# A change to a kernel

A Trainium2 kernel in raw Bass. Each change is traced through the code before it is run; then its result is given, and at the end why.

## The kernel

This version passes the check below. Parts that the changes do not touch are left out, as marked.

~~~python
from contextlib import ExitStack
import concourse.bass as bass
from concourse import mybir
F32 = mybir.dt.float32
BF16 = mybir.dt.bfloat16
I32 = mybir.dt.int32
ALU = mybir.AluOpType
ACT = mybir.ActivationFunctionType
AX = mybir.AxisListType
P = 128
N = 3125
C = 256
NT = (N + P - 1) // P
E_REAL = 53125
ET = (E_REAL + P - 1) // P
H, D = 4, 64
NREL = 64
MD = 32
NS = ET + NT - 1
SC = 4
SP_ = NS // SC
G = 4
NG = NS // G
UN = 10
RG = 5
# ... lines 26 to 32 stand in the diff
        self.eng, self.sem, self.base, self.n, self.per = eng, sem, base, 0, per
    def __call__(self, ins):
        ins.then_inc(self.sem, 1)
        self.n += 1
        self.eng.wait_ge(self.sem, self.base + self.n)
    def close(self):
        assert self.per is None or self.n == self.per, (self.n, self.per)
def wait(eng, sem, count):
    if isinstance(count, int) and count <= 0:
        return
    eng.wait_ge(sem, count)
# ... lines 44 to 46 left out
def load_values(nc, engine, ap, high):
    return nc.values_load_multi_w_load_instructions(ap, engines=(engine,), min_val=0, max_val=high,
                                                    skip_runtime_bounds_check_because="the step list holds node blocks only")[1]
def phase_project(nc, sem, T, d):
    s_ld, s_x, s_id, s_one, s_v, s_sq, s_a, s_p = (sem("pj_" + n) for n in
        ("loads", "x", "iota", "constants", "vector", "variance", "deviation", "pool"))
    s_xn, s_t, s_tc, s_mm, s_r, s_e, s_vb, s_k, s_qf, s_q3, s_kvb, s_ctx = (sem("pj_" + n) for n in
# ... lines 54 to 56 left out
    X, W, WQM, rstd, nmr = T["X"], T["W"], T["WQM"], T["rstd"], T["nmr"]
# ... lines 58 to 60 left out
    with nc.Block() as block:
        @block.sync
        def _(sp):
# ... lines 64 to 81 left out
        def _(pool):
# ... lines 83 to 98 left out
        def _(v):
# ... lines 100 to 103 left out
            q(v.tensor_copy(T["iota_f"][:, :], T["iota_i"][:, :]))
            q(v.tensor_copy(T["iota_p"][:, :], T["iota_pi"][:, :]))
            q(v.tensor_copy(T["mask"][:, :], T["node_i"][:, :]))
            q(v.tensor_scalar(T["mask"][:, :], T["mask"][:, :], float(N), None, ALU.is_lt))
            v.tensor_scalar(T["ident"][:, :], T["iota_f"][:, :], T["iota_p"][:, 0:1], None, ALU.is_equal).then_inc(s_one, 1)
# ... lines 109 to 125 left out
            q(v.tensor_copy(T["bias"][:, 0:512], ps_n[:, 0, 0, :]))
            q(v.tensor_copy(T["bias"][:, 512:768], ps_n[:, 0, 1, 0:256]))
            q(v.tensor_scalar(T["bias"][:, 0:C], T["bias"][:, 0:C], 0.125, None, ALU.mult))
# ... lines 129 to 133 left out
                q(v.tensor_copy(vb[:, h, :, P:P + 1], T["onesr"][:, 0:2].unsqueeze(2)))
# ... lines 135 to 144 left out
                v.tensor_tensor(kvb[:, h, 0:C], ps_n[:, h, 0, C:2 * C], T["bias"][:, C:2 * C], ALU.add).then_inc(s_kvb, 1)
                v.wait_ge(s_e, i + 1)
                v.tensor_tensor(kvb[:, h, C:2 * C], ps_n[:, h, 1, 0:C], T["bias"][:, 2 * C:3 * C], ALU.add).then_inc(s_kvb, 1)
                v.scalar_tensor_tensor(out=T["QT"][:, :, i * P:(i + 1) * P], in0=ps_n[:, h, 2, C:2 * C].rearrange("p (a c) -> p a c", a=2),
                                       scalar=0.0, in1=ex[:, h, C:2 * C].rearrange("p (a c) -> p a c", a=2), op0=ALU.max, op1=ALU.add).then_inc(s_v, 1)
# ... lines 150 to 163 left out
        def _(a):
# ... lines 165 to 186 left out
        def _(pe):
# ... lines 188 to 197 left out
            def turn(i, h):
                pe.wait_ge(s_xn, i + 1)
                wait(pe, s_tc, i)
                pe.transpose(ps_t[:, 0, :], xnb[:, i % 3, 0:P], T["ident"][:, :])
                pe.transpose(ps_t[:, 1, :], xnb[:, i % 3, P:C], T["ident"][:, :]).then_inc(s_t, 1)
# ... lines 203 to 232 left out
def phase_steps(nc, sem, T, d):
    s_ld, s_v, s_io, s_pe, s_cp, s_g, s_st, s_rdy, s_tr, s_ev = (sem("st_" + n) for n in
        ("loads", "vector", "iota", "products", "copied", "gathered", "stored", "ready", "transposed", "evac"))
    EI, rows, DL = T["EI"], T["rows"], T["DL"]
    with nc.Block() as block:
        @block.sync
        def _(sp):
            sp.dma_start(T["last_i"][0:1, :], d["edges"][:, P - 1:P].rearrange("t a -> a t"), allow_slow_non_contiguous=True).then_inc(s_ld, 16)
            sp.wait_ge(s_rdy, 2)
            for c in range(SC):
                sp.dma_start(d["dl_rows"][c * SP_:(c + 1) * SP_, :], rows[0:SP_, 0, c, :]).then_inc(s_st, 16)
                sp.dma_start(d["ty_rows"][c * SP_:(c + 1) * SP_, :], rows[0:SP_, 1, c, :]).then_inc(s_st, 16)
            sp.wait_ge(s_st, 2 * SC * 16)
        @block.gpsimd
        def _(pool):
            pool.iota(T["t_i"][0:1, :], [[1, ET]], base=0, channel_multiplier=0).then_inc(s_io, 1)
            pool.iota(T["s_i"][:, :], [[SP_, SC]], base=0, channel_multiplier=1).then_inc(s_io, 1)
            pool.wait_ge(s_cp, 1)
            for c in range(SC):
                pool.indirect_dma_start(EI[0:SP_, c, :], None, d["edges"], bass.IndirectOffsetOnAxis(ap=T["tI"][0:SP_, c:c + 1], axis=0)).then_inc(s_g, 16)
        @block.vector
        def _(v):
# ... lines 255 to 296 left out
        def _(pe):
            pe.wait_ge(s_rdy, 1)
            pe.matmul(T["ps_a"][:, 0:ET], T["onesr"][0:1, :], T["st"][0:1, :], start=True, stop=True).then_inc(s_pe, 1)
            pe.wait_ge(s_v, 12)
            for c in range(SC):
                m = pe.transpose(T["ps_a"][0:1, c * SP_:(c + 1) * SP_], T["bS"][0:SP_, c:c + 1], T["ident"][0:SP_, 0:SP_])
            m.then_inc(s_pe, 1)
            pe.wait_ge(s_rdy, 2)
            for c in range(SC):
                pe.transpose(T["ps_a"][:, c * SP_:(c + 1) * SP_], T["srow"][0:SP_, c, :], T["ident"][0:SP_, 0:SP_])
                m = pe.transpose(T["ps_b"][:, c * SP_:(c + 1) * SP_], DL[0:SP_, c, :], T["ident"][0:SP_, 0:SP_])
            m.then_inc(s_pe, 1)
# ... lines 309 to 319 left out
def gather_rows(pool, table, ixs, rows, s_ix, s_g):
    def group(j, u):
        pool.wait_ge(s_ix, UN * j + u + 1)
        pool.nop(nofuse=True)
        for k in range(G):
            c0 = ((u % RG) * G + k) * C
# ... lines 326 to 330 left out
def phase_scores(nc, sem, T, d):
    s_bc = [sem(f"sc_rows{h}") for h in range(2)]
    s_g = [[sem(f"sc_gathered{h}{k}") for k in range(G)] for h in range(RG)]
    s_ix, s_oh, s_q, s_ku, s_pr, s_done, s_ld, s_rel = (sem("sc_" + n) for n in
        ("indices", "onehots", "products", "modified", "multiplied", "reduced", "loads", "relations"))
    with nc.Block() as block:
        @block.sync
        def _(sp):
            sp.dma_start(T["rel"][:, :], d["g_rel_w"]).then_inc(s_ld, 16)
            def group(j, u):
                g, h = UN * j + u, u % 2
                wait(sp, s_oh, 2 * g - 2)
                sp.dma_start(T["dlb"][:, h, :], d["dl_rows"][bass.ds(g * G, G), :].rearrange("s e -> (s e)").unsqueeze(0).broadcast_to([P, G * P])).then_inc(s_bc[h], 16)
                sp.dma_start(T["tyb"][:, h, :], d["ty_rows"][bass.ds(g * G, G), :].rearrange("s e -> (s e)").unsqueeze(0).broadcast_to([NREL, G * P])).then_inc(s_bc[h], 16)
            each_group(sp, group)
        @block.scalar
        def _(a):
            each_group(a, lambda j, u: feed_group(a, T, T["ixs"], s_ix, s_ku, UN * j + u, u))
        @block.gpsimd
        def _(pool):
            gather_rows(pool, d["ktab"], T["ixs"], T["KG"], s_ix, s_g)
        @block.tensor
        def _(pe):
            pe.wait_ge(s_rel, 6)
            def group(j, u):
# ... lines 356 to 358 left out
                at = load_values(nc, mybir.EngineType.PE, T["qRow"][0:1, bass.ds(g * G, G)], (NT - 1) * 3 * C)
# ... lines 360 to 369 left out
        def _(v):
# ... lines 371 to 378 left out
            def onehots(j, u):
# ... lines 380 to 425 left out
def phase_softmax_weights(nc, sem, T, d):
    s_v, s_pe, s_in, s_lr, s_e, s_c, s_x, s_ev = (sem("sm_" + n) for n in
# ... lines 428 to 431 left out
    def flat(t):
# ... lines 433 to 435 left out
    with nc.Block() as block:
        @block.tensor
        def _(pe):
# ... lines 439 to 458 left out
        def _(a):
            a.wait_ge(s_in, 1)
            a.activation(ST[0:R, :, :], ST[0:R, :, :], ACT.Exp).then_inc(s_x, 1)
        @block.vector
        def _(v):
# ... lines 464 to 497 left out
def phase_aggregate(nc, sem, T, d):
    s_g = [[sem(f"ag_gathered{h}{k}") for k in range(G)] for h in range(RG)]
    s_ix, s_oh, s_w, s_wc, s_o, s_acc = (sem("ag_" + n) for n in ("indices", "onehots", "weighted", "weights", "products", "added"))
    A = C + H
    WV = T["WV"]
    with nc.Block() as block:
        @block.scalar
        def _(a):
            def group(j, u):
                g, h = UN * j + u, u % 2
                feed_group(a, T, T["ixv"], s_ix, s_w, g, u)
                wait(a, s_o, (g - 1) * G)
                a.copy(WV[:, h, :, C:A], T["S"][:, bass.ds(g * G * H, G * H)].rearrange("p (k h) -> p k h", h=H)).then_inc(s_wc, 1)
            each_group(a, group)
        @block.gpsimd
        def _(pool):
            gather_rows(pool, d["vtab"], T["ixv"], T["VG"], s_ix, s_g)
        @block.tensor
        def _(pe):
            def group(j, u):
                g, h = UN * j + u, u % 2
                pe.wait_ge(s_oh, (g + 1) * G)
                pe.wait_ge(s_w, g + 1)
                pe.wait_ge(s_wc, g + 1)
                wait(pe, s_acc, (g - 1) * G + 1)
                for k in range(G):
                    pe.matmul(T["ps_o"][:, h * G + k, 0:A], T["PM"][:, h, k, :], WV[:, h, k, :], start=True, stop=True).then_inc(s_o, 1)
            each_group(pe, group)
        @block.vector
        def _(v):
            v.memset(T["ACC"][:, :], 0.0).then_inc(s_acc, 1)
            def weigh(j, u):
                g, h = UN * j + u, u % 2
                wait(v, s_o, (g - 1) * G)
                for k in range(G):
                    v.tensor_scalar(T["PM"][:, h, k, :], T["iota_f"][:, :], T["DC"][:, bass.ds(g * G + k, 1)], None, ALU.is_equal).then_inc(s_oh, 1)
                for k in range(G):
                    v.wait_ge(s_g[u % RG][k], landed(j, u))
                v.tensor_tensor(WV[:, h, :, 0:C].rearrange("p k (x d) -> p k x d", d=D),
                                T["VG"][:, (u % RG) * G * C:(u % RG + 1) * G * C].rearrange("p (k x d) -> p k x d", d=D, x=H),
                                T["S"][:, bass.ds(g * G * H, G * H)].rearrange("p (k x) -> p k x", x=H).unsqueeze(3).broadcast_to([P, G, H, D]), ALU.mult).then_inc(s_w, 1)
            def add(j, u):
                g, h = UN * j + u, u % 2
                at = load_values(nc, mybir.EngineType.DVE, T["aRow"][0:1, bass.ds(g * G, G)], (NT - 1) * A)
                for k in range(G):
                    v.wait_ge(s_o, g * G + k + 1)
                    v.wait_ge(s_acc, g * G + k + 1)
                    acc = T["ACC"][:, bass.ds(at[k], A)]
                    v.tensor_tensor(acc, acc, T["ps_o"][:, h * G + k, 0:A], ALU.add).then_inc(s_acc, 1)
            weigh(0, 0)
            for u in range(1, UN):
                weigh(0, u)
                add(0, u - 1)
            with v.Fori(1, NG // UN, 1) as j:
                weigh(j, 0)
                add(j - 1, UN - 1)
                for u in range(1, UN):
                    weigh(j, u)
# ... lines 556 to 565 stand in the diff
    X, rstd, nmr, QT, ACC, Y, VB = (T[n] for n in ("X", "rstd", "nmr", "QT", "ACC", "Y", "VB"))
    ps_t2, ps_y, mT = T["ps_t2"], T["ps_y"], T["mT"]
    CH = [(n0, min(512, NT * P - n0)) for n0 in range(0, NT * P, 512)]
    acc3 = ACC[:, :].rearrange("p (t a) -> p t a", a=A)
    def chunk(t, c):
        return t[:, c * CT_:(c + 1) * CT_, :]
    def over_chunk(row):
        return row.unsqueeze(1).broadcast_to([P, CT_, C])
    with nc.Block() as block:
        @block.sync
        def _(sp):
            sp.dma_start(T["WP"][:, :, :], d["m_WprojT"].rearrange("(k p) n -> p k n", p=P)).then_inc(s_ld, 16)
            for c in range(NC_):
                sp.dma_start(chunk(VB, c), d["vtab"][c * CT_ * P:(c + 1) * CT_ * P, :].rearrange("(t p) c -> p t c", p=P)).then_inc(s_vt, 16)
            for n in ("gamma", "beta"):
                sp.dma_start(T[n][:, :], d["g_" + n].rearrange("(a n) -> a n", a=1).broadcast_to([P, C])).then_inc(s_ld, 16)
            for j, n in enumerate(("g_bo", "m_bproj")):
                sp.dma_start(T["bias2"][:, j, :], d[n].rearrange("(a n) -> a n", a=1).broadcast_to([P, C])).then_inc(s_ld, 16)
# ... lines 584 to 589 stand in the diff
            pool.iota(T["rank_i"][:, :], [[-1, NEXP]], base=NEXP, channel_multiplier=0).then_inc(s_i, 1)
            pool.iota(T["bd_e"][:, :], [[1, P]], base=0, channel_multiplier=0).then_inc(s_i, 1)
            pool.wait_ge(s_ld, 16 * 8)
            pool.tensor_tensor(T["bias2"][:, 1, :], T["bias2"][:, 1, :], T["beta"][:, :], ALU.add).then_inc(s_i, 1)
            pool.wait_ge(s_i, 4)
            for c in range(NC_):
                pool.wait_ge(s_xn, (c + 1) * CT_)
                pool.tensor_tensor(chunk(Y, c), chunk(Y, c), over_chunk(T["bias2"][:, 0, :]), ALU.add).then_inc(s_pb, 1)
                pool.tensor_tensor(chunk(X, c), chunk(X, c), over_chunk(T["bias2"][:, 1, :]), ALU.add).then_inc(s_pb, 1)
            for c in range(NC_):
                pool.wait_ge(s_yn, (c + 1) * CT_)
                pool.tensor_tensor(chunk(Y, c), chunk(Y, c), over_chunk(T["gamma"][:, :]), ALU.mult).then_inc(s_yg, 1)
        @block.vector
        def _(v):
            q = Seq(v, s_v)
            v.wait_ge(s_i, 3)
            q(v.tensor_copy(T["rank"][:, :], T["rank_i"][:, :]))
# ... lines 607 to 609 left out
            for a in range(2):
                q(v.tensor_scalar(T["KS"][:, a, :], T["BD"][:, :], T["CTX"][:, a, P:P + 1], None, ALU.mult))
                v.tensor_tensor(T["CB"][:, a, :], T["CTX"][:, a, 0:P], T["BD"][:, :], ALU.mult).then_inc(s_c, 1)
# ... lines 613 to 615 left out
            v.tensor_copy(T["M"][:, :, :], T["ps_s2"][:, :].rearrange("p (a c) -> p a c", a=2)).then_inc(s_m, 1)
# ... lines 617 to 626 left out
            def messages(c):
# ... lines 628 to 650 left out
            def inverse_deviation(k):
# ... lines 652 to 660 left out
                v.tensor_scalar(nmr[:, :], nmr[:, :], -1.0, None, ALU.mult).then_inc(s_sq, 1)
            inverse_deviation(1)
            v.wait_ge(s_q, NT)
            for c in range(NC_):
                v.wait_ge(s_yg, c + 1)
                q(v.tensor_tensor(chunk(X, c), chunk(X, c), chunk(Y, c), ALU.add))
                for t in range(c * CT_, (c + 1) * CT_):
                    v.bn_stats(T["stats2"][:, t, :], X[:, t, :]).then_inc(s_v, 1)
                q.n += CT_
            inverse_deviation(2)
            v.wait_ge(s_sq, 4)
            for i in range(NT):
                v.tensor_scalar(Y[:, i, :], X[:, i, :], rstd[:, i:i + 1], nmr[:, i:i + 1], ALU.mult, ALU.add).then_inc(s_xf, 1)
            v.wait_ge(s_gl, NT)
            LG, mx, eq = T["LG"], T["mx"], T["eq"]
            b3 = lambda t: t[:, :].unsqueeze(2).broadcast_to([P, NT, NEXP])
            q(v.tensor_tensor(LG[:, :, :], T["ps_s2"][:, 0:NT * NEXP].rearrange("p (t e) -> p t e", e=NEXP),
                              T["gb"][:, :].unsqueeze(1).broadcast_to([P, NT, NEXP]), ALU.add))
            q(v.tensor_reduce(mx[:, :], LG[:, :, :], AX.X, ALU.max))
            v.tensor_tensor(LG[:, :, :], LG[:, :, :], b3(mx), ALU.subtract).then_inc(s_sq, 1)
            v.wait_ge(s_a, 3)
# ... lines 682 to 697 stand in the diff
            for i in range(NT):
                a.activation(Y[:, i, :], X[:, i, :], ACT.Identity, scale=rstd[:, i:i + 1], bias=nmr[:, i:i + 1]).then_inc(s_xn, 1)
            for i in range(NT):
                a.wait_ge(s_t, i + 1)
                wait(a, s_y, i - 1)
                a.copy(mT[:, i % 2, :, :], ps_t2[:, i % 2, 0:C].rearrange("p (k n) -> p k n", k=2)).then_inc(s_tc, 1)
            a.wait_ge(s_sq, 1)
            a.activation(rstd[:, :], rstd[:, :], ACT.Sqrt).then_inc(s_a, 1)
            a.wait_ge(s_sq, 2)
            for i in range(NT):
                a.activation(Y[:, i, :], Y[:, i, :], ACT.Identity, scale=rstd[:, i:i + 1], bias=nmr[:, i:i + 1]).then_inc(s_yn, 1)
            a.wait_ge(s_sq, 3)
# ... lines 710 to 716 stand in the diff
        def _(pe):
            pe.wait_ge(s_c, 2)
            for a in range(2):
                m = pe.transpose(T["ps_s2"][:, a * P:(a + 1) * P], T["CB"][:, a, :], T["ident"][:, :])
            m.then_inc(s_pe, 1)
            pe.wait_ge(s_ld, 16 * 8)
            pe.wait_ge(s_ct, 1)
            for a in range(2):
                m = pe.matmul(T["ps_s2"][:, a * C:(a + 1) * C], T["CT"][:, a, :], T["WP"][:, a, :], start=True, stop=True)
            m.then_inc(s_pe, 1)
            for j, (a, n0, w) in enumerate([(a, n0, w) for a in range(2) for n0, w in CH]):
                wait(pe, s_ra, j - 1)
                pe.matmul(T["ps_d"][:, j % 2, 0:w], T["KS"][:, a, :], QT[:, a, n0:n0 + w], start=True, stop=True).then_inc(s_nd, 1)
            pe.wait_ge(s_m, 1)
            pe.wait_ge(s_ra, 2 * len(CH))
            def turn(n, rows):
                for k in range(2):
                    m = pe.transpose(ps_t2[:, n % 2, k * P:(k + 1) * P], rows[:, k * P:(k + 1) * P], T["ident"][:, :])
                m.then_inc(s_t, 1)
            def turn_messages(i):
                pe.wait_ge(s_ms, i // CT_ + 1)
                wait(pe, s_tc, i - 1)
                turn(i, acc3[:, i, 0:C])
            turn_messages(0)
            for i in range(NT):
                if i + 1 < NT:
                    turn_messages(i + 1)
                pe.wait_ge(s_tc, i + 1)
                wait(pe, s_q, i - 2)
# ... lines 746 to 748 left out
                    m = pe.matmul(ps_y[:, i % 3, C:2 * C], QT[:, k, i * P:(i + 1) * P], T["M"][:, k, :], start=(k == 0), stop=(k == 1))
                m.then_inc(s_y, 1)
            def turn_normed(i):
                pe.wait_ge(s_xf, i + 1)
                pe.wait_ge(s_tc, NT + i - 1)
                turn(i, Y[:, i, :])
            turn_normed(0)
            for i in range(NT):
                if i + 1 < NT:
# ... lines 758 to 856 stand in the diff
    d["ktab"] = nc.dram_tensor("ktab", (NT * P, C), F32).ap()
# ... lines 858 to 863 stand in the diff
        T = {}
        def sbuf(stack, spec):
            for n, (shape, dt) in spec.items():
                T[n] = stack.enter_context(nc.sbuf_tensor(n, list(shape), dt))
# ... lines 868 to 877 stand in the diff
                sbuf(ph, {"W": ((P, 2, 5 * C), F32), "WQM": ((P, 2, C), F32), "brow": ((1, 3 * C), F32), "qe": ((P, 2), F32),
                          "qbc": ((P, 2, P), F32), "bias": ((P, 3 * C), F32), "stats": ((P, NT, 6), F32), "qf": ((P, 2, C), F32), "mv": ((P, NT, 2), F32),
                          "xnb": ((P, 3, C), F32), "xnT": ((P, 2, 2, P), F32), "kvb": ((P, 2, 2 * C), F32),
                          "ex": ((P, 2, 2 * C), F32), "kb": ((P, 2, C), F32), "vb": ((P, 2, 2, P + 1), F32), "mask": ((P, NT), F32),
                          "iota_i": ((P, P), I32), "iota_pi": ((P, 1), I32), "node_i": ((P, NT), I32)})
                psum(ph, {"ps_n": ((P, 2, 3, 512), F32), "ps_t": ((P, 2, P), F32), "ps_c": ((P, 2, P + 1), F32)})
                phase_project(nc, sem, T, d)
            sbuf(gnn, {"SRC": ((P, NS), I32), "DC": ((P, NS), F32), "qRow": ((1, NS), I32), "aRow": ((1, NS), I32), "penf": ((P, SC, P), F32),
                       "penb": ((P, SC, P), F32), "valid": ((P, SC, P), F32), "S": ((P, NS * H), F32)})
            with ExitStack() as ph:
# ... lines 888 to 892 left out
                phase_steps(nc, sem, T, d)
            with ExitStack() as ph:
# ... lines 895 to 899 left out
                phase_scores(nc, sem, T, d)
            with ExitStack() as ph:
# ... lines 902 to 905 left out
                phase_softmax_weights(nc, sem, T, d)
            with ExitStack() as ph:
                sbuf(ph, {"VG": ((P, RG * G * C), F32), "WV": ((P, 2, G, C + H), F32), "PM": ((P, 2, G, P), F32), "ixv": ((P, RG, G), I32)})
                psum(ph, {"ps_o": ((P, 2 * G, 512), F32)})
                phase_aggregate(nc, sem, T, d)
            if dbg == "S":
                s_o = sem("s_o")
                with nc.Block() as block:
                    @block.sync
                    def _(sp):
                        sp.dma_start(d["out_S"], T["S"][:, :]).then_inc(s_o, 16)
# ... lines 917 to 923 stand in the diff
                      "bd_o": ((P, P), I32), "bd_e": ((P, P), I32), "BD": ((P, P), F32), "KS": ((P, 2, P), F32),
# ... lines 925 to 939 stand in the diff
    import numpy as np
    g = {k: np.ascontiguousarray(v) for k, v in inputs.items()}
    a = {}
    a["x"] = np.concatenate([g["x"], np.zeros((NT * P - N, C), np.float32)])
    npad = ET * P - E_REAL
    pad = np.full((npad,), PADDST, np.int32)
    dst = np.concatenate([np.full((1,), -1, np.int32), g["dst"], pad, pad[:1]])
    z = np.zeros((npad,), np.int32)
# ... lines 948 to 970 left out
~~~

## The check

Each version is built for the chip and then run in the instruction-level simulator with its race detector on. The run must end, and the outputs must be finite and agree with the reference within bounds. A version can fail by a data race, a semaphore race, a deadlock, NaN or inf, wrong values, a read of memory that it has not written, or a refusal by the build. The simulator fills memory that was never written with NaN and refuses most reads of bytes that still belong to an earlier tile.

## Change 1, to the kernel above

~~~diff
--- before.py
+++ after.py
@@ -26,7 +26,15 @@
 BIG = 1.0e30
 EPS = 1.0e-5
 NEXP, HID = 8, 512
+LAST = N - (NT - 1) * P
+HC = HID // P
+W1C = 2 * HID + HC
+SLOTS = 256
+NTILE = (2 * N + NEXP * (SLOTS - 1)) // SLOTS
+UE = 4
+NSLOT = NTILE * SLOTS
 PADDST = 4095
+assert NTILE % UE == 0 and N % P != 0
 assert SC * SP_ == NS and NG * G == NS and NG % UN == 0 and UN % RG == 0 and UN % 2 == 0
 class Seq:
     def __init__(self, eng, sem, base=0, per=None):
@@ -556,10 +564,10 @@
                     add(j, u - 1)
             add(NG // UN - 1, UN - 1)
 def phase_combine(nc, sem, T, d):
-    s_ld, s_vt, s_i, s_v, s_c, s_pe, s_ct, s_m, s_a, s_t, s_tc, s_y, s_q, s_sq, s_xf, s_nd, s_ra, s_gl, s_ms, s_xn, s_pb, s_yn, s_yg = (sem("cb_" + n) for n in
+    s_ld, s_vt, s_i, s_v, s_c, s_pe, s_ct, s_m, s_a, s_t, s_tc, s_y, s_q, s_sq, s_xf, s_nd, s_ra, s_gl, s_ms, s_xn, s_pb, s_yn, s_yg, s_xt = (sem("cb_" + n) for n in
         ("loads", "v_rows", "iota", "vector", "context", "context_turned", "context_copied", "mix_matrix", "scalar",
          "turned", "turned_copied", "rows", "mixed", "variance", "normed", "denominators", "reciprocals", "logits",
-         "messages", "first_normed", "biases_added", "second_normed", "scaled"))
+         "messages", "first_normed", "biases_added", "second_normed", "scaled", "rows_stored"))
     A = C + H
     CT_ = 5
     NC_ = NT // CT_
@@ -584,6 +592,10 @@
             sp.dma_start(T["Wo"][:, :, :], d["g_Wo"].rearrange("(k p) n -> p k n", p=P)).then_inc(s_ld, 16)
             sp.dma_start(T["GW"][:, :, :], d["f_gate_w"].rearrange("(k p) n -> p k n", p=P)).then_inc(s_ld, 16)
             sp.dma_start(T["gb"][:, :], d["f_gate_b"].rearrange("(a n) -> a n", a=1).broadcast_to([P, NEXP])).then_inc(s_ld, 16)
+            for c in range(NC_):
+                sp.wait_ge(s_xf, (c + 1) * CT_)
+                sp.dma_start(d["xtab"][c * CT_ * P:(c + 1) * CT_ * P, :].rearrange("(t p) c -> p t c", p=P), chunk(Y, c)).then_inc(s_xt, 16)
+            sp.wait_ge(s_xt, 16 * NC_)
         @block.gpsimd
         def _(pool):
             pool.iota(T["bd_o"][:, :], [[0, P]], base=0, channel_multiplier=1).then_inc(s_i, 1)
@@ -682,16 +694,14 @@
             q(v.tensor_reduce(mx[:, :], LG[:, :, :], AX.X, ALU.add))
             q(v.reciprocal(mx[:, :], mx[:, :]))
             q(v.tensor_tensor(LG[:, :, :], LG[:, :, :], b3(mx), ALU.mult))
-            q(v.memset(T["CW"][:, :, :], 0.0))
             for r in range(2):
-                q(v.tensor_reduce(mx[:, :], LG[:, :, :], AX.X, ALU.max))
-                q(v.tensor_tensor(eq[:, :, :], LG[:, :, :], b3(mx), ALU.is_equal))
+                top, sel = T["PV"][:, r, :], T["SEL"][:, r, :, :]
+                q(v.tensor_reduce(top, LG[:, :, :], AX.X, ALU.max))
+                q(v.tensor_tensor(eq[:, :, :], LG[:, :, :], top.unsqueeze(2).broadcast_to([P, NT, NEXP]), ALU.is_equal))
                 q(v.tensor_tensor(eq[:, :, :], eq[:, :, :], T["rank"][:, :].unsqueeze(1).broadcast_to([P, NT, NEXP]), ALU.mult))
-                q(v.tensor_reduce(T["fr"][:, :], eq[:, :, :], AX.X, ALU.max))
-                q(v.tensor_tensor(eq[:, :, :], T["rank"][:, :].unsqueeze(1).broadcast_to([P, NT, NEXP]), b3(T["fr"]), ALU.is_equal))
-                q(v.tensor_tensor(T["sel"][:, :, :], eq[:, :, :], LG[:, :, :], ALU.mult))
-                q(v.tensor_tensor(T["CW"][:, :, :], T["CW"][:, :, :], T["sel"][:, :, :], ALU.add))
-                q(v.tensor_scalar(eq[:, :, :], eq[:, :, :], -2.0, None, ALU.mult))
+                q(v.tensor_reduce(mx[:, :], eq[:, :, :], AX.X, ALU.max))
+                q(v.tensor_tensor(sel, T["rank"][:, :].unsqueeze(1).broadcast_to([P, NT, NEXP]), b3(mx), ALU.is_equal))
+                q(v.tensor_scalar(eq[:, :, :], sel, -2.0, None, ALU.mult))
                 q(v.tensor_tensor(LG[:, :, :], LG[:, :, :], eq[:, :, :], ALU.add))
         @block.scalar
         def _(a):
@@ -710,7 +720,8 @@
             a.activation(rstd[:, :], rstd[:, :], ACT.Sqrt).then_inc(s_a, 1)
             for i in range(NT):
                 a.wait_ge(s_t, NT + i + 1)
-                a.copy(T["XF"][:, :, i * P:(i + 1) * P], ps_t2[:, i % 2, 0:C].rearrange("p (k n) -> p k n", k=2)).then_inc(s_tc, 1)
+                wait(a, s_gl, i - 1)
+                a.copy(mT[:, i % 2, :, :], ps_t2[:, i % 2, 0:C].rearrange("p (k n) -> p k n", k=2)).then_inc(s_tc, 1)
             a.wait_ge(s_sq, 5)
             a.activation(T["LG"][:, :, :], T["LG"][:, :, :], ACT.Exp).then_inc(s_a, 1)
         @block.tensor
@@ -758,99 +769,260 @@
                     turn_normed(i + 1)
                 pe.wait_ge(s_tc, NT + i + 1)
                 for k in range(2):
-                    m = pe.matmul(T["ps_s2"][:, i * NEXP:(i + 1) * NEXP], T["XF"][:, k, i * P:(i + 1) * P], T["GW"][:, k, :],
+                    m = pe.matmul(T["ps_s2"][:, i * NEXP:(i + 1) * NEXP], mT[:, i % 2, k, :], T["GW"][:, k, :],
                                   start=(k == 0), stop=(k == 1))
                 m.then_inc(s_gl, 1)
-def phase_experts(nc, sem, T, d):
-    s_w = [sem(f"ex_weights{h}") for h in range(2)]
-    s_b, s_h, s_hg, s_y, s_acc, s_ct, s_cc, s_o = (sem("ex_" + n) for n in
-        ("b2", "hidden", "activated", "rows", "added", "weights_turned", "weights_copied", "stored"))
-    TC = 5
-    NCH, CW_ = NT // TC, TC * P
-    HC = HID // P
-    X, XF = T["X"], T["XF"]
+def phase_route(nc, sem, T, d):
+    s_ld, s_i, s_v, s_m, s_pe, s_oh, s_mm, s_inv = (sem("rt_" + n) for n in
+        ("loads", "iota", "vector", "chosen", "counts", "onehots", "placed", "slots"))
+    s_w = sem("rt_weights")
+    SEL, M, TE, INC, posf = (T[n] for n in ("SEL", "Msel", "TE", "INC", "posf"))
+    NA = 2 * NT
+    NB = NSLOT // P
+    ps_m, ps_inv = T["ps_m"], T["ps_inv"]
     with nc.Block() as block:
         @block.sync
         def _(sp):
-            sp.dma_start(T["b2"][:, :], d["f_b2"]).then_inc(s_b, 16)
             for e in range(NEXP):
-                if e >= 2:
-                    sp.wait_ge(s_acc, NT + (e - 1) * NT)
-                sp.dma_start(T["W1"][:, e % 2, :, :], d["f_W1"][e].rearrange("(k p) n -> p k n", p=P)).then_inc(s_w[e % 2], 16)
-                sp.dma_start(T["W2"][:, e % 2, :, :], d["f_W2"][e].rearrange("(k p) n -> p k n", p=P)).then_inc(s_w[e % 2], 16)
-                sp.dma_start(T["b1"][:, e % 2, :], d["f_b1"][e].rearrange("(k p) -> p k", p=P), allow_slow_non_contiguous=True).then_inc(s_w[e % 2], 16)
-            sp.wait_ge(s_acc, NT * (NEXP + 1))
-            for t in range(NT):
-                r = min(P, N - t * P)
-                sp.dma_start(d["out"][t * P:t * P + r, :], X[0:r, t, :]).then_inc(s_o, 16)
-            sp.wait_ge(s_o, 16 * NT)
+                w1 = T["W1"][:, e * W1C:(e + 1) * W1C]
+                sp.dma_start(w1[:, 0:2 * HID].rearrange("p (k n) -> p k n", k=2), d["f_W1"][e].rearrange("(k p) n -> p k n", p=P)).then_inc(s_w, 16)
+                sp.dma_start(w1[:, 2 * HID:W1C], d["f_b1"][e].rearrange("(k p) -> p k", p=P), allow_slow_non_contiguous=True).then_inc(s_w, 16)
+                sp.dma_start(T["W2"][:, e * HC * C:(e + 1) * HC * C].rearrange("p (k n) -> p k n", k=HC),
+                             d["f_W2"][e].rearrange("(k p) n -> p k n", p=P)).then_inc(s_w, 16)
+                sp.dma_start(T["B2"][:, e * C:(e + 1) * C], d["f_b2"][e:e + 1, :].broadcast_to([P, C])).then_inc(s_w, 16)
+            sp.wait_ge(s_w, 64 * NEXP)
+        @block.gpsimd
+        def _(pool):
+            pool.iota(T["as_i"][:, :], [[P, NA]], base=1, channel_multiplier=1).then_inc(s_i, 1)
+            pool.iota(T["sl_i"][:, :], [[P, NB]], base=0, channel_multiplier=1).then_inc(s_i, 1)
+            pool.iota(T["tl_i"][:, :], [[1, NTILE]], base=0, channel_multiplier=0).then_inc(s_i, 1)
+        @block.vector
+        def _(v):
+            q = Seq(v, s_v)
+            v.wait_ge(s_i, 3)
+            q(v.tensor_copy(T["asg"][:, :], T["as_i"][:, :]))
+            q(v.tensor_copy(T["slot"][:, :], T["sl_i"][:, :]))
+            q(v.tensor_copy(T["tl"][:, :], T["tl_i"][:, :]))
+            q(v.tensor_scalar(T["LT"][:, :], T["iota_f"][:, :], T["iota_p"][:, 0:1], None, ALU.is_gt))
+            q(v.tensor_scalar(T["real"][:, :], T["asg"][:, 0:NT], float(N), None, ALU.is_le))
+            q(v.tensor_tensor(M[:, :, :], SEL[:, 0, :, :], SEL[:, 1, :, :], ALU.add))
+            v.tensor_tensor(M[:, :, :], M[:, :, :], T["real"][:, :].unsqueeze(2).broadcast_to([P, NT, NEXP]), ALU.mult).then_inc(s_m, 1)
+            q(v.memset(T["keep"][:, :, :], 1.0))
+            q(v.memset(T["keep"][:, :, 0:1], 0.0))
+            v.wait_ge(s_pe, 1)
+            q(v.tensor_copy(TE[:, :, :], ps_m[:, 1, 0:NT * NEXP].rearrange("p (t e) -> p e t", e=NEXP)))
+            q(v.tensor_tensor_scan(INC[:, :, :].rearrange("p e t -> p (e t)"), T["keep"][:, :, :].rearrange("p e t -> p (e t)"),
+                                   TE[:, :, :].rearrange("p e t -> p (e t)"), 0.0, ALU.mult, ALU.add))
+            q(v.tensor_scalar(T["cnt_e"][:, :], INC[:, :, NT - 1], float(SLOTS - 1), None, ALU.add))
+            q(v.tensor_copy(T["cnt_i"][:, :], T["cnt_e"][:, :]))
+            q(v.tensor_scalar(T["cnt_i"][:, :], T["cnt_i"][:, :], SLOTS.bit_length() - 1, None, ALU.logical_shift_right))
+            q(v.tensor_copy(T["cnt_e"][:, :], T["cnt_i"][:, :]))
+            q(v.tensor_tensor_scan(T["base"][:, :], T["onesr"][:, 0:NEXP], T["cnt_e"][:, :], 0.0, ALU.mult, ALU.add))
+            q(v.tensor_tensor(T["base"][:, :], T["base"][:, :], T["cnt_e"][:, :], ALU.subtract))
+            q(v.tensor_tensor(T["ge"][:, :, :], T["tl"][:, :].unsqueeze(2).broadcast_to([P, NTILE, NEXP]),
+                              T["base"][:, :].unsqueeze(1).broadcast_to([P, NTILE, NEXP]), ALU.is_ge))
+            q(v.tensor_reduce(T["ex_t"][:, :], T["ge"][:, :, :], AX.X, ALU.add))
+            for n, width in enumerate((W1C, HC * C, C)):
+                q(v.tensor_scalar(T["tl"][:, :], T["ex_t"][:, :], -1.0, float(width), ALU.add, ALU.mult))
+                q(v.tensor_copy(T["off"][:, n, :], T["tl"][:, :]))
+            q(v.tensor_scalar(T["base"][:, :], T["base"][:, :], float(SLOTS), None, ALU.mult))
+            q(v.tensor_tensor(INC[:, :, :], INC[:, :, :], TE[:, :, :], ALU.subtract))
+            q(v.tensor_tensor(INC[:, :, :], INC[:, :, :], T["base"][:, :].unsqueeze(2).broadcast_to([P, NEXP, NT]), ALU.add))
+            q(v.tensor_tensor(M[:, :, :], ps_m[:, 0, 0:NT * NEXP].rearrange("p (t e) -> p t e", e=NEXP),
+                              INC[:, :, :].rearrange("p e t -> p t e"), ALU.add))
+            q(v.tensor_scalar(T["real"][:, :], T["real"][:, :], -1.0, -float(NSLOT), ALU.add, ALU.mult))
+            for r in range(2):
+                q(v.tensor_tensor(SEL[:, r, :, :], SEL[:, r, :, :], M[:, :, :], ALU.mult))
+                q(v.tensor_reduce(posf[:, r * NT:(r + 1) * NT], SEL[:, r, :, :], AX.X, ALU.add))
+                q(v.tensor_tensor(posf[:, r * NT:(r + 1) * NT], posf[:, r * NT:(r + 1) * NT], T["real"][:, :], ALU.add))
+            q(v.tensor_copy(T["pos_i"][:, :], posf[:, :]))
+            q(v.tensor_scalar(T["pos_h"][:, :], T["pos_i"][:, :], P.bit_length() - 1, None, ALU.logical_shift_right))
+            q(v.tensor_scalar(T["pos_i"][:, :], T["pos_i"][:, :], P - 1, None, ALU.bitwise_and))
+            q(v.tensor_copy(T["hi_f"][:, :], T["pos_h"][:, :]))
+            q(v.tensor_copy(T["lo_f"][:, :], T["pos_i"][:, :]))
+            for a in range(NA):
+                wait(v, s_mm, a - 3)
+                v.tensor_scalar(T["OHh"][:, a % 4, :], T["iota_f"][:, 0:NB], T["hi_f"][:, a:a + 1], None, ALU.is_equal).then_inc(s_oh, 1)
+                v.tensor_scalar(T["OHl"][:, a % 4, :], T["iota_f"][:, :], T["lo_f"][:, a:a + 1], T["asg"][:, a:a + 1], ALU.is_equal,
+                                ALU.mult).then_inc(s_oh, 1)
+            v.wait_ge(s_mm, NA)
+            v.tensor_copy(T["inv"][0:NB, :], ps_inv[0:NB, 0:P]).then_inc(s_inv, 1)
+            v.wait_ge(s_mm, NA + 1)
+            vv, t1 = T["vv"][:, :], T["t1"][:, :]
+            q(v.tensor_copy(vv, ps_inv[:, 128:128 + NB]))
+            q(v.tensor_scalar(t1, vv, 0.0, None, ALU.is_equal))
+            q(v.tensor_scalar(T["slot"][:, :], T["slot"][:, :], float(NA * P + 1), None, ALU.add))
+            q(v.tensor_tensor(t1, t1, T["slot"][:, :], ALU.mult))
+            q(v.tensor_tensor(t1, t1, vv, ALU.add))
+            q(v.tensor_scalar(t1, t1, -1.0, None, ALU.add))
+            q(v.tensor_copy(T["DI"][:, :], t1))
+            q(v.tensor_scalar(t1, vv, float(NT * P), -float(NT * P), ALU.is_gt, ALU.mult))
+            q(v.tensor_tensor(vv, vv, t1, ALU.add))
+            q(v.tensor_scalar(vv, vv, -1.0, 0.0, ALU.add, ALU.max))
+            q(v.tensor_copy(T["GI"][:, :], vv))
         @block.tensor
         def _(pe):
-            pe.wait_ge(s_b, 16)
-            for t in range(NT):
-                if t:
-                    pe.wait_ge(s_cc, t)
-                pe.transpose(T["ps_w"][0:NEXP, 0:P], T["CW"][:, t, :], T["ident"][:, :]).then_inc(s_ct, 1)
-                pe.wait_ge(s_cc, t + 1)
-                if t:
-                    pe.wait_ge(s_acc, t)
-                pe.matmul(T["ps_o2"][:, 0, 0:C], T["cT"][0:NEXP, :], T["b2"][:, :], start=True, stop=True).then_inc(s_y, 1)
-            for e in range(NEXP):
-                pe.wait_ge(s_w[e % 2], 48 * (e // 2 + 1))
-                def chunk(j):
-                    g = e * NCH + j
-                    for m in range(HC):
-                        if e > 0 or not isinstance(j, int):
-                            pe.wait_ge(s_hg, (g - 1) * HC + m + 1)
-                        for w in range(2):
-                            for k in range(2):
-                                r = pe.matmul(T["ps_h"][:, m % 2, w, 0:CW_ // 2], T["W1"][:, e % 2, k, m * P:(m + 1) * P],
-                                              XF[:, k, bass.ds(j * CW_ + w * CW_ // 2, CW_ // 2)], start=(k == 0), stop=(k == 1))
-                        r.then_inc(s_h, 1)
-                        if m < HC - 1 and m >= 1:
-                            pe.wait_ge(s_hg, g * HC + m)
-                    pe.wait_ge(s_hg, (g + 1) * HC)
-                    for t in range(TC):
-                        n = g * TC + t
-                        pe.wait_ge(s_acc, (n - 1 if t else n) + NT)
-                        for m in range(HC):
-                            r = pe.matmul(T["ps_o2"][:, t % 2, 0:C],
-                                          T["HT"][:, m, t * P:(t + 1) * P], T["W2"][:, e % 2, m, :], start=(m == 0), stop=(m == HC - 1))
-                        r.then_inc(s_y, 1)
-                chunk(0)
-                with pe.Fori(1, NCH, 1) as j:
-                    chunk(j)
+            pe.wait_ge(s_m, 1)
+            flat = M[:, :, :].rearrange("p t e -> p (t e)")
+            pe.matmul(ps_m[:, 0, 0:NT * NEXP], T["LT"][:, :], flat, start=True, stop=True)
+            pe.matmul(ps_m[:, 1, 0:NT * NEXP], T["onesr"][:, :], flat, start=True, stop=True).then_inc(s_pe, 1)
+            for a in range(NA):
+                pe.wait_ge(s_oh, 2 * a + 2)
+                pe.matmul(ps_inv[0:NB, 0:P], T["OHh"][:, a % 4, :], T["OHl"][:, a % 4, :], start=(a == 0), stop=(a == NA - 1)).then_inc(s_mm, 1)
+            pe.wait_ge(s_inv, 1)
+            pe.transpose(ps_inv[:, 128:128 + NB], T["inv"][0:NB, :], T["ident"][0:NB, 0:NB]).then_inc(s_mm, 1)
+def phase_experts(nc, sem, T, d):
+    s_gx = [sem(f"ex_gathered{u}") for u in range(UE)]
+    s_sc = [sem(f"ex_scattered{u}") for u in range(UE)]
+    s_gi, s_di, s_t, s_xt, s_wc, s_h, s_hg, s_y, s_ye = (sem("ex_" + n) for n in
+        ("gather_indices", "scatter_indices", "turned", "turned_copied", "weights_copied", "hidden", "activated", "rows", "rows_copied"))
+    NI = NTILE // UE
+    HB = SLOTS // P
+    XG, XT, WB, HT, YG = (T[n] for n in ("XG", "XT", "WB", "HT", "YG"))
+    def offset(engine, n, g, high):
+        return load_values(nc, engine, T["off"][0:1, n, bass.ds(g, 1)], high)[0]
+    def each_group_of_tiles(eng, body):
+        for u in range(UE):
+            body(0, u, True)
+        with eng.Fori(1, NI - 1, 1) as j:
+            for u in range(UE):
+                body(j, u, True)
+        for u in range(UE):
+            body(NI - 1, u, False)
+    with nc.Block() as block:
+        @block.gpsimd
+        def _(pool):
+            def gather(j, u):
+                pool.wait_ge(s_gi, UE * j + u + 1)
+                pool.nop(nofuse=True)
+                for w in range(HB):
+                    pool.indirect_dma_start(XG[:, (u * HB + w) * C:(u * HB + w + 1) * C], None, d["xtab"],
+                                            bass.IndirectOffsetOnAxis(ap=T["GX"][:, u, w:w + 1], axis=0)).then_inc(s_gx[u], 16)
+            def scatter(j, u, more):
+                pool.wait_ge(s_di, UE * j + u + 1)
+                pool.wait_ge(s_ye, (UE * j + u + 1) * HB)
+                pool.nop(nofuse=True)
+                for w in range(HB):
+                    pool.indirect_dma_start(d["ytab"], bass.IndirectOffsetOnAxis(ap=T["DX"][:, u, w:w + 1], axis=0),
+                                            YG[:, (u * HB + w) * C:(u * HB + w + 1) * C], None).then_inc(s_sc[u], 16)
+                if more:
+                    gather(j + 1, u)
+            for u in range(UE):
+                gather(0, u)
+            each_group_of_tiles(pool, scatter)
+            for u in range(UE):
+                pool.wait_ge(s_sc[u], 16 * HB * NI)
         @block.scalar
         def _(a):
-            for t in range(NT):
-                a.wait_ge(s_ct, t + 1)
-                a.copy(T["cT"][0:NEXP, :], T["ps_w"][0:NEXP, 0:P]).then_inc(s_cc, 1)
-            for e in range(NEXP):
-                a.wait_ge(s_w[e % 2], 48 * (e // 2 + 1))
-                def chunk(j):
-                    g = e * NCH + j
-                    a.wait_ge(s_y, g * TC + NT)
+            def gather_indices(j, u):
+                g = UE * j + u
+                wait(a, s_t, g - UE + 1)
+                a.copy(T["GX"][:, u, :], T["GI"][:, bass.ds(g * HB, HB)]).then_inc(s_gi, 1)
+            def weights(j, u):
+                g = UE * j + u
+                at = offset(mybir.EngineType.Activation, 0, g, (NEXP - 1) * W1C)
+                wait(a, s_hg, (g - 1) * HC)
+                a.copy(WB[:, u % 2, :], T["W1"][:, bass.ds(at, W1C)]).then_inc(s_wc, 1)
+            def tile(j, u, more):
+                g = UE * j + u
+                if more or u + 1 < UE:
+                    weights(j + (u + 1) // UE, (u + 1) % UE)
+                wait(a, s_sc[u], j * 16 * HB)
+                a.copy(T["DX"][:, u, :], T["DI"][:, bass.ds(g * HB, HB)]).then_inc(s_di, 1)
+                for m in range(HC):
+                    a.wait_ge(s_h, g * HC + m + 1)
+                    if m == 0:
+                        wait(a, s_y, (g - 1) * HB)
+                    a.activation(HT[:, u % 2, m, :], T["ps_h"][:, m % 2, 0:SLOTS], ACT.Gelu, bias=WB[:, u % 2, 2 * HID + m:2 * HID + m + 1]).then_inc(s_hg, 1)
+                if more:
+                    gather_indices(j + 1, u)
+            for u in range(UE):
+                gather_indices(0, u)
+            weights(0, 0)
+            each_group_of_tiles(a, tile)
+        @block.tensor
+        def _(pe):
+            def turn(j, u):
+                g = UE * j + u
+                pe.wait_ge(s_gx[u], (j + 1) * 16 * HB)
+                wait(pe, s_xt, g - 1)
+                for w in range(HB):
+                    for k in range(2):
+                        c0 = (u * HB + w) * C + k * P
+                        m = pe.transpose(T["ps_x"][:, u % 2, k * SLOTS + w * P:k * SLOTS + (w + 1) * P], XG[:, c0:c0 + P], T["ident"][:, :])
+                m.then_inc(s_t, 1)
+            def tile(j, u, more):
+                g = UE * j + u
+                at = offset(mybir.EngineType.PE, 1, g, (NEXP - 1) * HC * C)
+                pe.wait_ge(s_xt, g + 1)
+                pe.wait_ge(s_wc, g + 1)
+                for m in range(HC):
+                    wait(pe, s_hg, g * HC + m - 1)
+                    for k in range(2):
+                        r = pe.matmul(T["ps_h"][:, m % 2, 0:SLOTS], WB[:, u % 2, k * HID + m * P:k * HID + (m + 1) * P], XT[:, u % 2, k, :],
+                                      start=(k == 0), stop=(k == 1))
+                    r.then_inc(s_h, 1)
+                if more or u + 1 < UE:
+                    turn(j + (u + 1) // UE, (u + 1) % UE)
+                pe.wait_ge(s_hg, (g + 1) * HC)
+                for w in range(HB):
+                    wait(pe, s_ye, (g - 1) * HB + w + 1)
                     for m in range(HC):
-                        a.wait_ge(s_h, g * HC + m + 1)
-                        a.activation(T["HT"][:, m, :].rearrange("p (w n) -> p w n", w=2), T["ps_h"][:, m % 2, :, 0:CW_ // 2], ACT.Gelu,
-                                     bias=T["b1"][:, e % 2, m:m + 1]).then_inc(s_hg, 1)
-                chunk(0)
-                with a.Fori(1, NCH, 1) as j:
-                    chunk(j)
+                        r = pe.matmul(T["ps_y2"][:, w, 0:C], HT[:, u % 2, m, w * P:(w + 1) * P], T["W2"][:, bass.ds(at + m * C, C)],
+                                      start=(m == 0), stop=(m == HC - 1))
+                    r.then_inc(s_y, 1)
+            turn(0, 0)
+            each_group_of_tiles(pe, tile)
         @block.vector
         def _(v):
-            for t in range(NT):
-                v.wait_ge(s_y, t + 1)
-                v.tensor_tensor(X[:, t, :], X[:, t, :], T["ps_o2"][:, 0, 0:C], ALU.add).then_inc(s_acc, 1)
-            for e in range(NEXP):
-                with v.Fori(0, NCH, 1) as j:
-                    for t in range(TC):
-                        n = (e * NCH + j) * TC + t
-                        v.wait_ge(s_y, n + 1 + NT)
-                        v.wait_ge(s_acc, n + NT)
-                        x = X[:, bass.ds(j * TC + t, 1), :].rearrange("p a c -> p (a c)")
-                        v.scalar_tensor_tensor(out=x, in0=T["ps_o2"][:, t % 2, 0:C], scalar=T["CW"][:, bass.ds(j * TC + t, 1), e:e + 1].rearrange("p a b -> p (a b)"),
-                                               in1=x, op0=ALU.mult, op1=ALU.add).then_inc(s_acc, 1)
+            def turned(j, u):
+                g = UE * j + u
+                v.wait_ge(s_t, g + 1)
+                wait(v, s_h, (g - 1) * HC)
+                v.tensor_copy(XT[:, u % 2, :, :], T["ps_x"][:, u % 2, :].rearrange("p (k n) -> p k n", k=2)).then_inc(s_xt, 1)
+            def tile(j, u, more):
+                g = UE * j + u
+                if more or u + 1 < UE:
+                    turned(j + (u + 1) // UE, (u + 1) % UE)
+                at = offset(mybir.EngineType.DVE, 2, g, (NEXP - 1) * C)
+                wait(v, s_sc[u], j * 16 * HB)
+                for w in range(HB):
+                    v.wait_ge(s_y, g * HB + w + 1)
+                    v.tensor_tensor(YG[:, (u * HB + w) * C:(u * HB + w + 1) * C], T["ps_y2"][:, w, 0:C], T["B2"][:, bass.ds(at, C)], ALU.add).then_inc(s_ye, 1)
+            turned(0, 0)
+            each_group_of_tiles(v, tile)
+def phase_finish(nc, sem, T, d):
+    s_y = [sem(f"fi_rows{c}") for c in range(5)]
+    s_a, s_o = sem("fi_added"), sem("fi_stored")
+    X, YF = T["X"], T["YF"]
+    CT_ = NT // 5
+    with nc.Block() as block:
+        @block.sync
+        def _(sp):
+            for c in range(5):
+                for r in range(2):
+                    r0, full = (r * NT + c * CT_) * P, min(CT_, N // P - c * CT_)
+                    sp.dma_start(YF[:, r, c * CT_:c * CT_ + full, :], d["ytab"][r0:r0 + full * P, :].rearrange("(t p) c -> p t c", p=P)).then_inc(s_y[c], 16)
+            for r in range(2):
+                r0 = (r * NT + NT - 1) * P
+                sp.dma_start(YF[0:LAST, r, NT - 1, :], d["ytab"][r0:r0 + LAST, :]).then_inc(s_y[4], 16)
+            for c in range(5):
+                sp.wait_ge(s_a, (c + 1) * CT_ * 2)
+                full = min(CT_, N // P - c * CT_)
+                sp.dma_start(d["out"][c * CT_ * P:(c * CT_ + full) * P, :].rearrange("(t p) c -> p t c", p=P), X[:, c * CT_:c * CT_ + full, :]).then_inc(s_o, 16)
+            sp.dma_start(d["out"][(NT - 1) * P:N, :], X[0:LAST, NT - 1, :]).then_inc(s_o, 16)
+            sp.wait_ge(s_o, 16 * 6)
+        @block.vector
+        def _(v):
+            for c in range(5):
+                v.wait_ge(s_y[c], 64 if c == 4 else 32)
+                for r in range(2):
+                    for t in range(c * CT_, (c + 1) * CT_):
+                        if r:
+                            v.wait_ge(s_a, c * CT_ * 2 + t - c * CT_ + 1)
+                        n = LAST if t == NT - 1 else P
+                        v.scalar_tensor_tensor(out=X[0:n, t, :], in0=YF[0:n, r, t, :], scalar=T["PV"][0:n, r, t:t + 1], in1=X[0:n, t, :],
+                                               op0=ALU.mult, op1=ALU.add).then_inc(s_a, 1)
 DRAM_IN = ["x", "edges", "g_query", "g_Wq", "g_bq", "g_Wk", "g_bk", "g_Wv", "g_bv", "g_rel_w", "g_Wo", "g_bo", "g_gamma",
            "g_beta", "m_WqT", "m_WkvT", "m_WprojT", "m_bproj", "f_gate_w", "f_gate_b", "f_W1", "f_b1", "f_W2", "f_b2"]
 def build(nc, d, dbg=None):
@@ -858,6 +1030,8 @@
     d["vtab"] = nc.dram_tensor("vtab", (NT * P, C), F32).ap()
     d["dl_rows"] = nc.dram_tensor("dl_rows", (NS, P), BF16).ap()
     d["ty_rows"] = nc.dram_tensor("ty_rows", (NS, P), BF16).ap()
+    d["xtab"] = nc.dram_tensor("xtab", (NT * P, C), F32).ap()
+    d["ytab"] = nc.dram_tensor("ytab", (2 * NT * P + NSLOT, C), F32).ap()
     with ExitStack() as ctx:
         def sem(name):
             return ctx.enter_context(nc.semaphore(name))
@@ -868,10 +1042,12 @@
         def psum(stack, spec):
             for n, (shape, dt) in spec.items():
                 T[n] = stack.enter_context(nc.psum_tensor(n, list(shape), dt))
-        sbuf(ctx, {"X": ((P, NT, C), F32), "rstd": ((P, NT), F32), "nmr": ((P, NT), F32), "QT": ((P, 2, NT * P), F32),
+        sbuf(ctx, {"X": ((P, NT, C), F32), "rstd": ((P, NT), F32), "nmr": ((P, NT), F32),
+                   "SEL": ((P, 2, NT, NEXP), F32), "PV": ((P, 2, NT), F32),
                    "CTX": ((P, 2, P + 1), F32), "iota_f": ((P, P), F32), "iota_p": ((P, 1), F32), "ident": ((P, P), F32),
                    "onesr": ((P, P), F32), "zero": ((P, P + 1), F32)})
-        sbuf(ctx, {"CW": ((P, NT, NEXP), F32), "ACC": ((P, NT * (C + H)), F32)})
+        mid = ctx.enter_context(ExitStack())
+        sbuf(mid, {"QT": ((P, 2, NT * P), F32), "ACC": ((P, NT * (C + H)), F32)})
         with ExitStack() as gnn:
             sbuf(gnn, {"Q3": ((P, NT * 3 * C), BF16)})
             with ExitStack() as ph:
@@ -917,7 +1093,6 @@
                         sp.dma_start(d["out_A"], T["ACC"][:, :]).then_inc(s_o, 16)
                         sp.wait_ge(s_o, 32)
                 return
-        sbuf(ctx, {"XF": ((P, 2, NT * P), F32)})
         with ExitStack() as ph:
             sbuf(ph, {"Y": ((P, NT, C), F32), "VB": ((P, NT, C), F32), "Wo": ((P, 2, C), F32), "WP": ((P, 2, C), F32), "GW": ((P, 2, NEXP), F32),
                       "bias2": ((P, 2, C), F32), "gb": ((P, NEXP), F32), "gamma": ((P, C), F32), "beta": ((P, C), F32),
@@ -925,15 +1100,33 @@
                       "CB": ((P, 2, P), F32), "CT": ((P, 2, P), F32), "M": ((P, 2, C), F32), "dv": ((P, 512), F32),
                       "iz": ((P, NT, H), F32), "dn": ((P, NT, H), F32), "stats2": ((P, NT, 6), F32),
                       "mv2": ((P, NT, 2), F32), "mT": ((P, 2, 2, P), F32), "LG": ((P, NT, NEXP), F32),
-                      "mx": ((P, NT), F32), "fr": ((P, NT), F32), "eq": ((P, NT, NEXP), F32), "sel": ((P, NT, NEXP), F32),
+                      "mx": ((P, NT), F32), "eq": ((P, NT, NEXP), F32),
                       "rank": ((P, NEXP), F32), "rank_i": ((P, NEXP), I32)})
             psum(ph, {"ps_s2": ((P, 2 * C), F32), "ps_d": ((P, 2, 512), F32), "ps_t2": ((P, 2, 512), F32), "ps_y": ((P, 3, 2 * C), F32)})
             phase_combine(nc, sem, T, d)
+        mid.close()
+        with ExitStack() as ffn:
+            NB, HB = NSLOT // P, SLOTS // P
+            sbuf(ffn, {"W1": ((P, NEXP * W1C), F32), "W2": ((P, NEXP * HC * C), F32), "B2": ((P, NEXP * C), F32),
+                       "GI": ((P, NB), I32), "DI": ((P, NB), I32), "off": ((P, 3, NTILE), I32)})
+            with ExitStack() as ph:
+                sbuf(ph, {"Msel": ((P, NT, NEXP), F32), "TE": ((P, NEXP, NT), F32), "INC": ((P, NEXP, NT), F32), "keep": ((P, NEXP, NT), F32),
+                          "posf": ((P, 2 * NT), F32), "as_i": ((P, 2 * NT), I32), "sl_i": ((P, NB), I32), "tl_i": ((P, NTILE), I32),
+                          "asg": ((P, 2 * NT), F32), "slot": ((P, NB), F32), "tl": ((P, NTILE), F32), "LT": ((P, P), F32),
+                          "real": ((P, NT), F32), "cnt_e": ((P, NEXP), F32), "cnt_i": ((P, NEXP), I32), "base": ((P, NEXP), F32),
+                          "ge": ((P, NTILE, NEXP), F32), "ex_t": ((P, NTILE), F32), "pos_i": ((P, 2 * NT), I32),
+                          "pos_h": ((P, 2 * NT), I32), "hi_f": ((P, 2 * NT), F32), "lo_f": ((P, 2 * NT), F32),
+                          "OHh": ((P, 4, NB), F32), "OHl": ((P, 4, P), F32), "inv": ((NB, P), F32), "vv": ((P, NB), F32), "t1": ((P, NB), F32)})
+                psum(ph, {"ps_m": ((P, 2, 512), F32), "ps_inv": ((P, 512), F32)})
+                phase_route(nc, sem, T, d)
+            with ExitStack() as ph:
+                sbuf(ph, {"XG": ((P, UE * SLOTS * C // P), F32), "YG": ((P, UE * SLOTS * C // P), F32), "GX": ((P, UE, HB), I32),
+                          "DX": ((P, UE, HB), I32), "WB": ((P, 2, W1C), F32), "XT": ((P, 2, 2, SLOTS), F32), "HT": ((P, 2, HC, SLOTS), F32)})
+                psum(ph, {"ps_h": ((P, 2, 512), F32), "ps_x": ((P, 2, 512), F32), "ps_y2": ((P, 2, 512), F32)})
+                phase_experts(nc, sem, T, d)
         with ExitStack() as ph:
-            sbuf(ph, {"W1": ((P, 2, 2, HID), F32), "W2": ((P, 2, HID // P, C), F32), "b1": ((P, 2, HID // P), F32),
-                      "b2": ((NEXP, C), F32), "cT": ((NEXP, P), F32), "HT": ((P, HID // P, 5 * P), F32)})
-            psum(ph, {"ps_w": ((P, P), F32), "ps_o2": ((P, 2, 512), F32), "ps_h": ((P, 2, 2, 512), F32)})
-            phase_experts(nc, sem, T, d)
+            sbuf(ph, {"YF": ((P, 2, NT, C), F32)})
+            phase_finish(nc, sem, T, d)
 DBG=None
 OUTS={"out":(N,C)}
 def lay_out(inputs):
~~~

### Trace

1. The hunks, in order.
- Constants: LAST=53, HC=4, W1C=1028, NTILE=8290//256=32, UE=4, NSLOT=8192; hence NB=64, HB=2, NI=8.
- `phase_combine` gains `s_xt`.
- SP stores `Y` to `xtab` in 5 chunks, on `s_xf` and `s_xt`.
- Top-2 now writes `PV` and `SEL`; `CW`, `fr`, `sel` go.
- The second ACT copy loop writes `mT[i%2]` behind `s_gl`.
- The gate matmul reads `mT`; new `phase_route`, `phase_experts`, `phase_finish`.
- DRAM `xtab` (3200 rows), `ytab` (14592 rows).
- `QT`, `ACC` move to stack `mid`; `XF` goes; new SBUF and PSUM tensors.

2. `xtab` store. Chunk c waits `s_xf >= 5(c+1)`, incremented only by the DVE writes of `Y[:, i, :]` on a FIFO queue. No printed line writes `Y` afterwards, and `sp.wait_ge(s_xt, 16 * NC_)` = 80 covers all five DMAs.

3. Can the copy into `mT[i%2]` overwrite a live operand? At i=2 `wait(a, s_gl, 1)` means gate matmul 0 finished; at i=24 the value 23 covers matmul 22. For i=0 and 1 the earlier readers are first-loop matmuls. ACT waits `s_t >= NT+i+1`, and the Trainium skill, "TensorE: Matmul & The Clock Gate", states that matmuls start and end in program order, so those readers are done. No cycle forms, since PE issues matmul i-2 before `turn_normed(i)`.

4. Top-2. `top` is the row maximum, `mx` the highest rank among ties, `sel` the one-hot. Every step goes through `q`. `PV*(y+b2)` summed over r equals the old `CW` weighting plus `CW@b2`.

5. Route counts. `asg[p,a] = 1+p+128a`, so `real` is 1 for nodes below 3125. `LT[k,m] = m>k` gives the exclusive prefix over partitions in `ps_m` bank 0; bank 1 holds tile totals. The writer of `onesr` is left out; the printed `vb` copy uses it on all partitions. DVE reads `ps_m` and rewrites `M` and `real` only after `v.wait_ge(s_pe, 1)`, attached to the second matmul, which itself follows `s_m`. The scan resets at t=0 through `keep`. `(count+255)>>8` summed over 8 experts is at most 32 tiles. `ex_t-1` picks the last expert with `base <= tile`, which skips empty experts and gives 7 for spare tiles. Offsets peak at 7196, 7168 and 1792; the widest reads end at 8224, 8192 and 2048, exactly the tensor widths.

6. Inverse map. Padded nodes get +8192, so `hi_f >= 64` and match no column of `iota_f[:, 0:64]`. Slot `a%4` is rewritten after `s_mm >= a-3`: at a=4, matmul 0; at a=49, value 46 covers matmul 45. PE waits `s_oh >= 2a+2`. The transpose lands in the bank of `ps_inv[0:64, 0:128]`. Can it collide with the DVE read? `pe.wait_ge(s_inv, 1)` orders it, and DVE then waits `s_mm >= 51`. `vv[p,b]` belongs to slot 128b+p, matching `sl_i`. `DI` is `asg-1` (row (25r+t)·128+p) or 6400+slot, at most 14591: unique and inside `ytab`. `GI` lies in 0..3124, with 0 for empty slots, all written in step 2. Both pointer scalars of the `OHl` instruction are F32. `s_w` is waited only at its full 512.

7. Experts, gather side, g=4j+u. `GX[u]` for g=4 is rewritten after `s_t >= 1`, the transposes of tile 0, which followed `s_gx[0] >= 32`. The gather into `XG[u]` follows `s_gi >= g+1`, so it inherits that order. Could later increments fill `s_gx[u]`? The next pair on that semaphore is issued only after the transposes that waited on it. Gathers number 4+7·4=32; the last wait is 8·32=256.

8. Experts, two-slot buffers.
- `ps_x[u%2]`: `s_xt >= g-1` covers copy g-2.
- `XT[u%2]`: `s_h >= 4(g-1)` covers the hidden matmuls of g-2.
- `WB[u%2]`: `s_hg >= 4(g-1)` covers the bias reads of g-2 and, through `s_h`, its matmuls.
- `ps_h[m%2]`: g=1, m=0 waits `s_hg >= 3`, activation index 2, the last reader of bank 0.
- `HT[u%2]`: `s_y >= 2(g-1)` covers the output matmuls of g-2.
- `ps_y2[w]`: g=1, w=0 waits `s_ye >= 1`; g=31, w=1 waits 62, the add of (30,1).

Each half is its own 2 KiB bank, 6 banks in all. The stationary operands `WB` and `HT` have static addresses; only the moving `W2` is dynamic, as `XF` was. Column `k*256+w*128` of `ps_x` agrees with `XT[k, n]` and with `HT[..., w*P:]`.

9. Scatter side. `DX[u]` and `YG[u]` are rewritten after `s_sc[u] >= 32j`, both scatters of tile g-4. The scatter waits `s_di >= g+1` and `s_ye >= 2(g+1)`, and the next increments of `s_sc[u]` depend on those waiters. Scatters in flight on different semaphores write disjoint rows, by step 6. Pool ends on `s_sc[u] >= 256`. The ACT copies of I32 indices stay below 2^24.

10. Is there a cycle? PE in tile g runs `turn(g+1)`, needing gather g+1, which Pool issues after scatter g-3 and ACT's `gather_indices` in tile g-3. DVE's `turned(g+1)` needs `s_t >= g+2`, issued by PE before its `s_hg` wait. ACT's waits in tile g point to g-4, g-2 and the hidden matmuls of g. In loop trips j ≥ 1 every count is positive. At j=7 `more` is false and all four engines stop at tile 31.

11. Finish. For c=4, `full = min(5, 24-20) = 4`, and two 53-row loads join `s_y[4]`: four DMAs, 64. Only rows of real nodes are read, each scattered once. The r=1 update of tile t waits `s_a >= 10c+(t-5c)+1`, its own r=0 update. Stores wait `s_a >= 10(c+1)`; the last-tile store is issued after the wait for 50. `s_o` reaches 6·16=96.

12. Space. `mid` closes after the inner stacks, so release stays last-in first-out, and nothing later names `QT` or `ACC`. After it, the persistent tensors take about 31 KB, weights about 74 KB, the expert buffers about 37 KB and `YF` 51,200 bytes, far below about 208 KiB. Earlier phases grow by 1,000 bytes; their totals are partly left out. The removed waits belonged to the removed buffers, or to the accumulation into `X` and its stores, which `s_a` now orders. Order across phases rests on the `nc.Block()` boundary; `s_xt`, `s_w` and `s_sc` are drained before theirs.

13. Weighing. No step reached a fault. The riskiest new access is the rewrite of `YG[u]` and `DX[u]` against scatters still reading them, closed by `wait(v, s_sc[u], j * 16 * HB)` and `wait(a, s_sc[u], j * 16 * HB)`. What remains is a build refusal of a new form (indirect scatter) or how concurrent scatters into `ytab` are tracked, on which the Trainium skill does not say. The version is expected to pass.

Verdict before the run: it passes the check (chance of passing: 68 in 100).

### Result

The version passed the check.

## Why change 1 passed

A near version produced NaN or inf:

~~~text
NonfiniteError: ytab has 19200 nan elements, 11.71875%
~~~

From that version to this one:

~~~diff
--- before.py
+++ after.py
@@ -27,4 +27,5 @@
 EPS = 1.0e-5
 NEXP, HID = 8, 512
+LAST = N - (NT - 1) * P
 HC = HID // P
 W1C = 2 * HID + HC
@@ -1001,21 +1002,25 @@
             for c in range(5):
                 for r in range(2):
-                    r0 = (r * NT + c * CT_) * P
-                    sp.dma_start(YF[:, r, c * CT_:(c + 1) * CT_, :], d["ytab"][r0:r0 + CT_ * P, :].rearrange("(t p) c -> p t c", p=P)).then_inc(s_y[c], 16)
+                    r0, full = (r * NT + c * CT_) * P, min(CT_, N // P - c * CT_)
+                    sp.dma_start(YF[:, r, c * CT_:c * CT_ + full, :], d["ytab"][r0:r0 + full * P, :].rearrange("(t p) c -> p t c", p=P)).then_inc(s_y[c], 16)
+            for r in range(2):
+                r0 = (r * NT + NT - 1) * P
+                sp.dma_start(YF[0:LAST, r, NT - 1, :], d["ytab"][r0:r0 + LAST, :]).then_inc(s_y[4], 16)
             for c in range(5):
                 sp.wait_ge(s_a, (c + 1) * CT_ * 2)
                 full = min(CT_, N // P - c * CT_)
                 sp.dma_start(d["out"][c * CT_ * P:(c * CT_ + full) * P, :].rearrange("(t p) c -> p t c", p=P), X[:, c * CT_:c * CT_ + full, :]).then_inc(s_o, 16)
-            sp.dma_start(d["out"][(NT - 1) * P:N, :], X[0:N - (NT - 1) * P, NT - 1, :]).then_inc(s_o, 16)
+            sp.dma_start(d["out"][(NT - 1) * P:N, :], X[0:LAST, NT - 1, :]).then_inc(s_o, 16)
             sp.wait_ge(s_o, 16 * 6)
         @block.vector
         def _(v):
             for c in range(5):
-                v.wait_ge(s_y[c], 32)
+                v.wait_ge(s_y[c], 64 if c == 4 else 32)
                 for r in range(2):
                     for t in range(c * CT_, (c + 1) * CT_):
                         if r:
                             v.wait_ge(s_a, c * CT_ * 2 + t - c * CT_ + 1)
-                        v.scalar_tensor_tensor(out=X[:, t, :], in0=YF[:, r, t, :], scalar=T["PV"][:, r, t:t + 1], in1=X[:, t, :],
+                        n = LAST if t == NT - 1 else P
+                        v.scalar_tensor_tensor(out=X[0:n, t, :], in0=YF[0:n, r, t, :], scalar=T["PV"][0:n, r, t:t + 1], in1=X[0:n, t, :],
                                                op0=ALU.mult, op1=ALU.add).then_inc(s_a, 1)
 DRAM_IN = ["x", "edges", "g_query", "g_Wq", "g_bq", "g_Wk", "g_bk", "g_Wv", "g_bv", "g_rel_w", "g_Wo", "g_bo", "g_gamma",
~~~

The most exposed place is the read of `ytab` in `phase_finish`. The scatters write only rows named by `DI`: `asg-1` for a real assignment, 6400+slot for an empty slot. Padded nodes get +8192 through `T["real"]` and match no column of `iota_f[:, 0:NB]`. Rows 3125–3199 and 6325–6399 are therefore never written, and the simulator holds NaN in unwritten memory.

The near version loaded `d["ytab"][r0:r0 + CT_ * P, :]`, 640 rows per DMA. The message fits one such load: 19200/256 = 75 rows = 3200−3125, and 75/640 = 11.71875%. It names no DMA, but only the two loads for c=4 cover such rows.

This version stays off those rows. `full = min(CT_, N // P - c * CT_)` is 4 at c=4, and the last tile loads only `r0:r0 + LAST`, 53 rows. `n = LAST if t == NT - 1 else P` keeps the update away from unloaded `YF` partitions, and `64 if c == 4 else 32` counts the four DMAs on `s_y[4]`.

The deciding rule comes from the check and the message: a load of never-written rows is flagged. In the near version the stray values would reach only partitions 53–127 of tile 24, which `X[0:N - (NT - 1) * P, NT - 1, :]` does not store; on a chip, not run.

The trace in hindsight. Step 11 decided it: "Only rows of real nodes are read", resting on step 6. Step 13 ranked `YG`/`DX` riskiest; the near failure lay in the `ytab` loads.

Step 12, "Earlier phases grow by 1,000 bytes", is false for `phase_combine`: it also loses `XF` (25,600), `fr` (100) and `sel` (800), net −25,500. Step 10's list of ACT waits omits `s_t >= g+1` (transposes of g) and `s_hg >= 4g`; neither closes a cycle. Its "issued by PE before its `s_hg` wait" holds only for `pe.wait_ge(s_hg, (g + 1) * HC)`: the waits `wait(pe, s_hg, g * HC + m - 1)` come before `turn(g+1)`, and they close no cycle either, since they need only activations whose hidden matmuls PE has already issued.

Step 5 rested on the left-out writer of `onesr`, step 12 on `nc.Block()` ordering. The result settles step 13's doubts for the build and the simulator: indirect scatter is accepted, and the concurrent scatters raise no race. The chip: not run.

To carry over. When a change fills a DRAM table by indirect scatter and reads it back with plain tiled loads, list the rows no index names (here the padded nodes of the last tile), and check that the loads, the compute on them and the semaphore counts all stop at the real rows.
